# A change to a kernel

A Trainium2 kernel in raw Bass. Each change is traced through the code before it is run; then its result is given, and at the end why.

## The inputs

From the reference program:

~~~python
kernel_name = 'mk_adj_preln_d2_adj_r2_e2e5a5'
~~~

The reference program's inputs, by name, type and shape:

~~~text
x: float32 [32, 256, 128]
adj: float32 [256, 256]
L0_gnn_W1: float32 [128, 128]
L0_gnn_b1: float32 [128]
L0_gnn_W2: float32 [128, 128]
L0_gnn_b2: float32 [128]
L1_gnn_Wg0: float32 [128, 128]
L1_gnn_bg0: float32 [128]
L1_gnn_Wg1: float32 [128, 128]
L1_gnn_bg1: float32 [128]
L1_gnn_Wih: float32 [4, 512, 128]
L1_gnn_Whh: float32 [4, 512, 128]
L1_gnn_bih: float32 [4, 512]
L1_gnn_bhh: float32 [4, 512]
~~~

## The kernel

This version passes the check below. Parts that the changes do not touch are left out, as marked.

~~~python
from contextlib import ExitStack
import concourse.bass as bass
from concourse import mybir
F32 = mybir.dt.float32
BF16 = mybir.dt.bfloat16
ALU = mybir.AluOpType
ACT = mybir.ActivationFunctionType
AX = mybir.AxisListType
P = 128
TINY = 1e-30
E2_MIN = 1e-20
SEED = 1e-15
BIG = 1e15
MINOR_MIN = 1e-25
EPS = 1e-5
N_SKIP = 4
GATE = {"i": 0, "f": 1, "g": 2, "o": 3}
def gnn_kernel(nc, x, adj, W1, b1, W2, b2, Wg0, bg0, Wg1, bg1, Wih, Whh, bih, bhh, out):
    BATCH, N, D = x.shape
    NB = N // P
    K = N - 1
    WIDE_STEPS = P - 1
    CH = 16
    STEPS = N // 2
    ROWS = P // 2
    LANES = N // ROWS
    NCH = STEPS // CH
    WIDTH = (64, 128, 64)
    PTS = max(WIDTH)
    FINE = PTS // LANES
    SPAN = 4.0
    SWEEPS = len(WIDTH)
    CUTS = N // 16 - 1
    PAIRS = BATCH // 2
    GROUPS = BATCH // 4
    SLOTS = 4
    PHASE = {p: [(p, t, None) for t in range(p)] for p in range(2, N_SKIP + 1)}
    PHASE[1] = [(1, 0, 0), (1, 0, 1)]
    SETS = PAIRS // SLOTS
    UNITS = []
# ... lines 41 to 45 left out
    NU = len(UNITS)
    SUM_AT = (4, 70, 72, 138, 142)
    W3 = N // 3
    SIX = ((W3 + 1) // 2, W3 // 2)
    assert D == P and NB == 2
    with ExitStack() as ctx:
        def sb(name, shape, dt=F32):
            return ctx.enter_context(nc.sbuf_tensor(name, shape, dt))
        def sem(name):
            return ctx.enter_context(nc.semaphore(name))
        bank = [ctx.enter_context(nc.psum_tensor(f"bank{i}", [P, 512], F32)) for i in range(8)]
        ident = sb("ident", [P, NB, N]); below = sb("below", [P, NB, N]); ones = sb("ones", [P, P])
        grid = sb("grid", [P, WIDTH[0]]); fine = sb("fine", [P, FINE])
        tau_row = sb("tau_row", [P, LANES, 2, ROWS]); tau_col = sb("tau_col", [P, LANES])
# ... lines 60 to 62 left out
        X = sb("X", [P, NB, BATCH, D])
        H = sb("H", [P, NB, BATCH, D])
        O = sb("O", [P, NB, BATCH, D])
# ... lines 66 to 76 left out
        A = sb("A", [P, NB, N]); V = sb("V", [P, NB, N]); tmp = sb("tmp", [P, NB, N])
# ... lines 78 to 80 left out
        NG = sb("NG", [P, N, 2]); RC = sb("RC", [P, N, 2]); sh = sb("sh", [P, N])
        junk2 = sb("junk2", [P, 2, N])
        y = sb("y", [P, 2]); ym = sb("ym", [P, 2]); tm = sb("tm", [P, 2]); pc = sb("pc", [P, 2]); ncp = sb("ncp", [P, 2])
        xm = sb("xm", [P, 2]); cx = sb("cx", [P, 2]); zc = sb("zc", [P, 2]); sy = sb("sy", [P, 2]); yb = sb("yb", [P, 2]); vt = sb("vt", [P, 2])
        gqn = sb("gqn", [P, 1]); kc = sb("kc", [P, 1]); wk = sb("wk", [P, 1])
        Vh = sb("Vh", [P, NB, N]); VT = sb("VT", [P, NB, N]); sc = sb("sc", [P, N])
        Gs = sb("Gs", [P, NB, N]); Pm = sb("Pm", [P, NB, N]); PmT = sb("PmT", [P, NB, N])
        RT = sb("RT", [P, NB, N]); MT = sb("MT", [P, NB, N]); Rm = sb("Rm", [P, NB, N])
        o_rows = O[:].rearrange("p b a d -> p (b a d)").rearrange("p (r n) -> p r n", n=N)
        RVT, QT, Yn, IP = (o_rows[:, i:i + 2] for i in (24, 26, 28, 30))
        QTp = PmT
        dbc = sb("dbc", [P, N]); ne2 = sb("ne2", [P, N + 1])
        gl = sb("gl", [P, N]); gh = sb("gh", [P, N]); off = sb("off", [P, N]); bnd = sb("bnd", [P, 8])
        lam = sb("lam", [P, PTS]); pa = sb("pa", [P, PTS]); pm = sb("pm", [P, PTS]); pr = sb("pr", [P, PTS])
        sgn = sb("sgn", [P, CH + 1, PTS], BF16); chg = sb("chg", [P, CH, PTS], BF16)
        unit_row = ones[:, 0:PTS]
        shift_sum = sb("shift_sum", [P, PTS + 1])
        R = o_rows[:, 18:22].rearrange("p r n -> p (r n)").rearrange("p (b k j) -> p b k j", b=NB, j=2)
        poly = o_rows[:, 0:9].rearrange("p r (i w) -> p (r i) w", w=PTS)
        ind0, ind1 = (o_rows[:, i:i + 2].rearrange("p r n -> p (r n)") for i in (10, 12))
        down = o_rows[:, 14:15].rearrange("p r (i w) -> p (r i) w", w=PTS)
        mid = o_rows[:, 15:18].rearrange("p r (i w) -> p (r i) w", w=PTS)
        cnt = sb("cnt", [P, LANES]); lo = sb("lo", [P, LANES]); junk3 = sb("junk3", [P, LANES, 64]); lamj = sb("lamj", [P, 2])
        dl4, q4, r4, gam, delta, aa, bb, zl, zr = (o_rows[:, i:j] for i, j in (
            (0, 4), (4, 8), (8, 12), (12, 14), (14, 16), (16, 18), (18, 20), (20, 22), (22, 24)))
        gmin = sb("gmin", [P, 2]); z = sb("z", [P, 2, N]); ssq = sb("ssq", [P, 2]); zn = sb("zn", [P, 2]); rn = sb("rn", [P, 2])
        nn4 = o_rows[:, 12:16]
        SEGS = 4 * (N // CH)
        uv = o_rows[:, 16:25].rearrange("p r n -> p (r n)")[:, 0:SEGS * 2 * (CH + 2)].rearrange("p (c e i) -> p c e i", e=2, i=CH + 2)
        vt_flat, pm_flat = (m[:].rearrange("p b n -> p (b n)") for m in (VT, Pm))
        seg = vt_flat[:, 0:4 * SEGS].rearrange("p (c o e) -> p c o e", o=2, e=2)
        term1 = vt_flat[:, 4 * SEGS:8 * SEGS].rearrange("p (h c e) -> p h c e", h=2, e=2)
        term0 = pm_flat[:, 0:2 * SEGS].rearrange("p (c e) -> p c e", e=2)
        lead = pm_flat[:, 2 * SEGS:4 * SEGS].rearrange("p (q c e) -> p q c e", q=4, e=2)
        segm = pm_flat[:, 4 * SEGS:5 * SEGS]
        prod = sb("prod", [P, 4, 2, 2]); lmag = sb("lmag", [P, 4, 2]); lmax = sb("lmax", [P, 4])
        rec = Wl[:].rearrange("p i k g d -> p (i k g d)")[:, 2048:2048 + 4 * (N // CH) * (CH + 1)].rearrange("p (q c i) -> p q c i", q=4, i=CH + 1)
        nbs = drow
        Zk, U, UT = Gs, A, V
        cut = {n: sb(f"cut_{n}", [P, 2, CUTS]) for n in ("e", "sg", "t", "a", "b", "g", "ok", "st", "w")}
        b16 = sb("b16", [P, 2, 16]); b32 = sb("b32", [P, 2, 8]); b64 = sb("b64", [P, 2, 4]); b128 = sb("b128", [P, 2, 2])
        pick = sb("pick", [P, 2, 8]); sig = sb("sig", [P, 2]); s1 = sb("s1", [P, 2]); s2 = sb("s2", [P, 2])
        w_rows = Wl[:].rearrange("p i k g d -> p (i k g d)").rearrange("p (r n) -> p r n", n=512)
        aggs, hid = w_rows[:, 0:2], w_rows[:, 2:4]
        b2bc = sb("b2bc", [P, D]); bg0m = sb("bg0m", [P, NB, D]); bg1m = sb("bg1m", [P, N])
        bg1row = sb("bg1row", [1, D])
        third = Wl[:].rearrange("p i k g d -> p (i k g d)")[:, 0:2 * 3 * 2 * SLOTS * W3].rearrange("p (e t a w) -> p e t a w", e=2, t=3, a=2 * SLOTS)
        HT = O[:].rearrange("p b a d -> p (b a d)").rearrange("p (a n) -> p a n", n=N)
        h_rows = H[:].rearrange("p b a d -> p (b a d)").rearrange("p (r n) -> p r n", n=N)
        gates = h_rows[:, 0:4 * SLOTS].rearrange("p (q g) n -> p q g n", g=4)
        cell, hst, ig, tc = (h_rows[:, (4 + i) * SLOTS:(5 + i) * SLOTS] for i in range(4))
        S = {n: sem(n) for n in """x_in adj_in w_in b_in lw_in consts dve_link colsum deg_rdy root0 diag_rdy drow_rdy lap_rdy
            lt_rdy adjT_rdy adjT_cp wlt_ps wlt_cp biases
            x_ready xrow_ready sig_ready root_ready g1_ready y_part y01_ready y0_ready y1_ready half_ready pb_ready p_ready c_ready
            xm_ready ym_ready vt_ready v_ready kc_ready ncp_ready sy_ready yb_ready t_ready s_ready prow_ready cx_ready gq_ready w_ready z_ready upd0 upd1 s_hist d0_ready seed_rdy half_upd
            ln_sum ln_mean ln_var ln_root ln_rstd ln_shift ln_norm
            wy_act wy_pool wy_pe poly_half sgn_ready chg_ready sweep_ps sweep_used ends_in ends_ps down_cp loc_in loc_ps sgn_carry
            z_norm z_root z_signed zt_ps zt_cp u_ps u_cp
            hT_ps hT_cp hw_ps hw_cp l0_agg l0_hids l1_y_ps l1_z_ps l0_o l0_os l0_y l0_x ln2_stats ln2_root ln2_norm ln2_relu
            l1_agg l1_aggs l1_y l1_ys l1_agg2 l1_agg2s l1_z l1_zs bgm_ps
            third_rdy gate_ps gate_act cell_rdy tanh_rdy h_rdy ig_rdy tr_ps out_add out_dma""".split()}
        block = ctx.enter_context(nc.Block())
        def halves(t):
            return t.rearrange("p (b n) -> p b n", b=NB)
        def window(c, p, t, part):
            if part is not None:
                return HT[:, 2 * c + part:2 * c + part + 1, :]
            if p == 2:
                return HT[:, 2 * c:2 * c + 2, t * P:(t + 1) * P]
            if p == 3:
                q = c % SLOTS
                return third[:, c // SLOTS % 2, t, 2 * q:2 * q + 2, :]
            o = (t % 2) * P
            return HT[:, 2 * c:2 * c + 2, o + t // 2:o + P:2]
        def sixth(rows, t, s):
            r, i = (3 * s + t) % 2, (3 * s + t) // 2
            return HT[:, rows, r * P + i:r * P + i + 3 * (SIX[s] - 1) + 1:3]
        def gate_at(p, q, i):
            n = 256 if p == 1 else 2 * (N // p)
            if p == 4:
                return bank[2 * q][:, n * i:n * (i + 1)]
            return bank[2 * q + i // 2][:, 256 * (i % 2):256 * (i % 2) + n]
        @block.sync
        def _(sp):
            sp.dma_start(adj_sb[:], adj.rearrange("(b p) n -> p b n", p=P)).then_inc(S["adj_in"], 16)
            xv = x.rearrange("a (p b) d -> p b a d", b=NB)
            for b in range(NB):
                sp.dma_start(X[:, b], xv[:, b]).then_inc(S["x_in"], 16)
            for t, w in ((W1s, W1), (W2s, W2), (Wg0s, Wg0), (Wg1s, Wg1)):
                sp.dma_start(t[:], w).then_inc(S["w_in"], 16)
            for i, w in enumerate((Wih, Whh)):
                sp.dma_start(Wl[:, i], w.rearrange("k (g p) d -> p k g d", p=P)).then_inc(S["lw_in"], 16)
            with nc.allow_non_contiguous_dma(reason="bias columns"):
                for i, w in enumerate((b1, bg1)):
                    sp.dma_start(bias_col[:, i:i + 1], w.rearrange("(p o) -> p o", o=1)).then_inc(S["b_in"], 16)
                for i, w in enumerate((b2, bg0)):
                    sp.dma_start(bias_row[:, i, :], w.rearrange("(o d) -> o d", o=1)).then_inc(S["b_in"], 16)
                sp.dma_start(bg1row[:], bg1.rearrange("(o d) -> o d", o=1)).then_inc(S["b_in"], 16)
                for i, w in enumerate((bih, bhh)):
                    sp.dma_start(gate_in[:, i], w.rearrange("k (g p) -> p k g", p=P)).then_inc(S["b_in"], 16)
            ov = out.rearrange("a (p b) d -> p b a d", b=NB)
            for c in range(PAIRS):
                sp.wait_ge(S["out_add"], c + 1)
                for b in range(NB):
                    sp.dma_start(ov[:, b, 2 * c:2 * c + 2], X[:, b, 2 * c:2 * c + 2]).then_inc(S["out_dma"], 16)
            sp.wait_ge(S["out_dma"], 16 * NB * PAIRS)
        @block.gpsimd
        def _(pool):
            g = nc.gpsimd
            for t, val in ((ident, 0.0), (ones, 1.0), (below, 1.0)):
                g.memset(t[:], val).then_inc(S["consts"], 1)
            pool.wait_ge(S["consts"], 3)
            g.affine_select(out=ident[:], in_=ident[:], compare_op=ALU.not_equal, fill=1.0, base=0,
                            pattern=[[P, NB], [-1, N]], channel_multiplier=1).then_inc(S["consts"], 1)
            g.affine_select(out=below[:], in_=below[:], compare_op=ALU.is_gt, fill=0.0, base=0,
                            pattern=[[P, NB], [-1, N]], channel_multiplier=1).then_inc(S["consts"], 1)
            for t, val in ((NG, 0.0), (RC, -1.0), (V, 0.0), (sgn, 1.0)):
                g.memset(t[:], val).then_inc(S["consts"], 1)
            g.memset(eps_col[:], EPS).then_inc(S["consts"], 1)
            g.iota(fine[:], pattern=[[1, FINE]], base=0, channel_multiplier=0, allow_small_or_imprecise_dtypes=True).then_inc(S["consts"], 1)
            g.iota(tau_row[:], pattern=[[2 * ROWS, LANES], [0, 2], [2, ROWS]], base=1 - N, channel_multiplier=0, allow_small_or_imprecise_dtypes=True).then_inc(S["consts"], 1)
            for i, o in enumerate((0, ROWS)):
                pool.wait_ge(S["consts"], 12 + 2 * i)
                g.iota(grid[o:o + ROWS], pattern=[[1, WIDTH[0]]], base=0, channel_multiplier=WIDTH[0], allow_small_or_imprecise_dtypes=True).then_inc(S["consts"], 1)
                pool.wait_ge(S["consts"], 13 + 2 * i)
                g.iota(tau_col[o:o + ROWS], pattern=[[2 * ROWS, LANES]], base=1 - N, channel_multiplier=2, allow_small_or_imprecise_dtypes=True).then_inc(S["consts"], 1)
            pool.wait_ge(S["consts"], 16)
            for o in range(2):
# ... lines 209 to 213 left out
            for k in range(K):
                c0 = k + 1
                b0 = 0 if k < P - 1 else 1
                w = 2 - b0
                pb = NG[:, k, 0:1]
                x, bs = R[:, b0:2, k, 0], slice(b0, 2)
                last = k + 1 == K
                pool.wait_ge(S["x_ready"], k + 1)
                if not last:
                    g.tensor_tensor(xm[:, bs], x, below[:, bs, c0], ALU.mult).then_inc(S["xm_ready"], 1)
                    pool.wait_ge(S["y1_ready"], k + 1)
                    if b0 == 0:
                        pool.wait_ge(S["y0_ready"], k + 1)
                    g.tensor_tensor(ym[:, bs], y[:, bs], below[:, bs, c0], ALU.mult).then_inc(S["ym_ready"], 1)
                    pool.wait_ge(S["pb_ready"], k + 1)
                    g.tensor_tensor(sy[:, bs], tmp[:, bs, c0 + 1], pb.to_broadcast([P, w]), ALU.mult).then_inc(S["sy_ready"], 1)
                    pool.wait_ge(S["sy_ready"], k + 1)
                    g.tensor_tensor(yb[:, bs], ym[:, bs], sy[:, bs], ALU.add).then_inc(S["yb_ready"], 1)
                    pool.wait_ge(S["yb_ready"], k + 1)
                    pool.wait_ge(S["c_ready"], k + 1)
                    g.tensor_tensor(tm[:, bs], yb[:, bs], RC[:, k, 0:1].to_broadcast([P, w]), ALU.mult).then_inc(S["t_ready"], 1)
                    g.tensor_tensor(kc[:], pb, RC[:, k, 1:2], ALU.mult).then_inc(S["kc_ready"], 1)
                else:
                    pool.wait_ge(S["pb_ready"], k + 1)
                if k:
                    pool.wait_ge(S["v_ready"], k)
                g.tensor_tensor(vt[:, bs], ident[:, bs, c0], pb.to_broadcast([P, w]), ALU.mult).then_inc(S["vt_ready"], 1)
                pool.wait_ge(S["vt_ready"], k + 1)
                g.tensor_tensor(V[:, bs, k], x, vt[:, bs], ALU.subtract).then_inc(S["v_ready"], 1)
                if k == SUM_AT[3] + 1:
                    pool.wait_ge(S["ln_rstd"], 1)
                    g.tensor_tensor(shift[:], nmean[:], rstd[:], ALU.mult).then_inc(S["ln_shift"], 1)
            def wy(i):
                act, me = S["wy_act"], S["wy_pool"]
                if i == 0:
                    pool.wait_ge(act, 1)
                    pool.wait_ge(S["v_ready"], K)
                    for b in range(NB):
                        ins = g.tensor_tensor(Vh[:, b], V[:, b], sc[:], ALU.mult)
# ... lines 253 to 257 left out
                elif i == 2:
                    pool.wait_ge(act, 4)
                    g.tensor_tensor(RT[:], ident[:], PmT[:], ALU.subtract).then_inc(me, 1)
                    g.tensor_tensor(MT[:], ident[:], PmT[:], ALU.add).then_inc(me, 1)
                elif i < 17 and i % 2 == 1:
# ... lines 263 to 287 left out
        def _(act):
# ... lines 289 to 295 left out
            def norm1(k):
                for first, what in zip(SUM_AT, ("sum", "mean", "var", "root", "norm")):
                    n = k - first
                    if not 0 <= n < (NB * BATCH if what in ("sum", "var", "norm") else 1):
                        continue
                    b, i = divmod(n, BATCH)
# ... lines 302 to 319 left out
            for k in range(K):
                c0 = k + 1
                bs = slice(0 if k < P - 1 else 1, 2)
                last = k + 1 == K
                act.wait_ge(S["sig_ready"], k + 1)
                a(root[:], bank[0][:, 0:1], ACT.Sqrt, scale=4.0).then_inc(S["root_ready"], 1)
                if not last:
                    act.wait_ge(S["p_ready"], k + 1)
                    act.wait_ge(S["c_ready"], k + 1)
                    a(ncp[:, bs], pc[:, bs], ACT.Identity, scale=RC[:, k, 1:2]).then_inc(S["ncp_ready"], 1)
                act.wait_ge(S["s_ready" if last else "gq_ready"], k + 1)
                a(sh[:, k:k + 1], bank[7 if k % 2 == 0 else 1][:, 0:1], ACT.Copy).then_inc(S["s_hist"], 1)
                norm1(k)
            act.wait_ge(S["c_ready"], K)
            a(sc[:], RC[:, :, 1], ACT.Sqrt, scale=-1.0).then_inc(S["wy_act"], 1)
            def evac(dst, src, scale=1.0):
                a(dst[:], halves(bank[src][:]), ACT.Copy, scale=scale).then_inc(S["wy_act"], 1)
# ... lines 337 to 446 left out
        def _(pe):
            mm = nc.tensor.matmul
            idf = ident[:, 0, 0:P]
            def mm256(dst, L, R):
                for m in range(NB):
                    for b in range(NB):
                        last = mm(bank[dst][:, m * N:(m + 1) * N], L[:, b, m * P:(m + 1) * P], R[:, b, :], start=(b == 0), stop=(b == 1))
                return last
            def tr256(dst, src):
                for b in range(NB):
                    for j in range(NB):
                        last = nc.tensor.transpose(bank[dst][:, j * N + b * P:j * N + (b + 1) * P], src[:, b, j * P:(j + 1) * P], idf)
                return last
# ... lines 460 to 474 left out
            tr256(2, A).then_inc(S["lt_rdy"], 1)
            pe.wait_ge(S["half_upd"], 1)
            pe.wait_ge(S["consts"], 22)
            mm(bank[2][:, 0:1], ident[:, 0, 0:1].to_broadcast([P, P]), A[:, 0, 0:1], start=True, stop=True).then_inc(S["d0_ready"], 1)
            for k in range(K):
                c0 = k + 1
                bl = (0, 1) if k < P - 1 else (1,)
                last = k + 1 == K
# ... lines 483 to 490 left out
                if k < P - 1:
                    if k:
                        pe.wait_ge(S["upd1"], k)
                    mm(bank[6][:, 0:1], A[:, 1, 0:P], R[:, 1, k, 0:1], start=True, stop=True).then_inc(S["y01_ready"], 1)
                if k >= 2:
                    pe.wait_ge(S["s_hist"], k - 1)
                pe.wait_ge(S["y1_ready"], k + 1)
                ins = mm(sb_[:, 0:2], y[:, 1:2].to_broadcast([P, P]), R[:, 1, k, :], start=True, stop=(k >= P - 1))
                if k < P - 1:
                    pe.wait_ge(S["y0_ready"], k + 1)
                    ins = mm(sb_[:, 0:2], y[:, 0:1].to_broadcast([P, P]), R[:, 0, k, :], start=False, stop=True)
                ins.then_inc(S["s_ready"], 1)
                if not last:
                    pe.wait_ge(S["p_ready"], k + 1)
                    for b in bl:
                        ins = nc.tensor.transpose(bank[5][:, b * P:(b + 1) * P], pc[:, b:b + 1].to_broadcast([P, P]), idf)
                    ins.then_inc(S["prow_ready"], 1)
            def wy(i):
                act, pool, me = S["wy_act"], S["wy_pool"], S["wy_pe"]
# ... lines 510 to 542 left out
            for s in range(SWEEPS):
# ... lines 544 to 567 left out
                for o in range(2):
                    last = mm(bank[6 + o][:, 0:2 * w], sel[:, o].rearrange("p a r -> p (a r)"), poly[:, 0:2, 0:w], start=True, stop=True)
                last.then_inc(S["ends_ps"], 1)
                if s == 0:
                    pe.wait_ge(S["loc_in"], 1)
                    for j in range(LANES):
                        mm(bank[7][:, j * P:j * P + w + 1], ind0[0:ROWS, j * P:(j + 1) * P], shift_sum[0:ROWS, 0:w + 1], start=True, stop=True)
                        last = mm(bank[7][:, j * P + w + 1:j * P + w + 2], ind1[0:ROWS, j * P:(j + 1) * P], ones[0:ROWS, 0:1], start=True, stop=True)
                    last.then_inc(S["loc_ps"], 1)
            pe.wait_ge(S["ln_norm"], NB * BATCH)
# ... lines 578 to 580 left out
            for c in range(PAIRS + 1):
# ... lines 582 to 587 left out
                if c >= 1:
# ... lines 589 to 592 left out
                    for j in range(4):
                        last = mm(bank[4 + e % 2][:, j * P:(j + 1) * P], aggs[:, e % 2, j * P:(j + 1) * P], W1s[:], start=True, stop=True)
                    last.then_inc(S["hw_ps"], 1)
            pe.wait_ge(S["hw_cp"], PAIRS)
            pe.wait_ge(S["w_in"], 64)
            pe.wait_ge(S["b_in"], 16 * 7)
            pe.wait_ge(S["down_cp"], SWEEPS)
            mm(bank[6][:, 0:D], ones[0:1, :], bias_row[:, 0, :], start=True, stop=True)
            for b in range(NB):
                last = mm(bank[6][0:1, N:2 * N], ones[:, 0:1], adjT[:, b, :], start=(b == 0), stop=(b == 1))
            last.then_inc(S["bgm_ps"], 1)
            pe.wait_ge(S["biases"], 2)
            for b in range(NB):
                mm(bank[5][:, b * P:(b + 1) * P], rowsum_T[:, b * P:(b + 1) * P], bias_row[:, 1, :], start=True, stop=True)
            mm(bank[5][:, N:2 * N], bg1row[:], rowsum_T[:], start=True, stop=True).then_inc(S["bgm_ps"], 1)
            pe.wait_ge(S["z_signed"], 1)
            for j in range(2):
# ... lines 610 to 616 left out
            def aggregate(dst, c, M):
                for a_ in range(2):
                    for b in range(NB):
                        last = mm(bank[dst][:, a_ * N:(a_ + 1) * N], H[:, b, 2 * c + a_, :], M[:, b, :], start=(b == 0), stop=(b == 1))
                return last
            pe.wait_ge(S["u_cp"], 1)
            pe.wait_ge(S["biases"], 3)
            for c in range(PAIRS + 2):
# ... lines 625 to 628 left out
                if 1 <= c <= PAIRS:
# ... lines 630 to 633 left out
                    for j in range(4):
                        last = mm(bank[4 + e % 2][:, j * P:(j + 1) * P], hid[:, e % 2, j * P:(j + 1) * P], W2s[:], start=True, stop=True)
                    last.then_inc(S["l0_o"], 1)
                if c >= 3 and c % 2:
# ... lines 638 to 647 left out
            for c in range(PAIRS + 1):
# ... lines 649 to 653 left out
                if c >= 1:
# ... lines 655 to 658 left out
                    for j in range(4):
                        last = mm(bank[2 + e % 2][:, j * P:(j + 1) * P], aggs[:, e % 2, j * P:(j + 1) * P], Wg0s[:], start=True, stop=True)
                    last.then_inc(S["l1_y_ps"], 1)
            for c in range(PAIRS + 1):
# ... lines 663 to 667 left out
                if c >= 1:
                    e = c - 1
                    pe.wait_ge(S["l1_agg2s"], e + 1)
                    if e >= 2:
                        pe.wait_ge(S["l1_zs"], e - 1)
                    mm(bank[6 + e % 2][:], Wg1s[:], aggs[:, e % 2], start=True, stop=True).then_inc(S["l1_z_ps"], 1)
            def give_back(c, dst):
                for a_ in range(2):
                    for b in range(NB):
                        last = nc.tensor.transpose(bank[dst][:, (b * 2 + a_) * P:(b * 2 + a_ + 1) * P], HT[:, 2 * c + a_, b * P:(b + 1) * P], idf)
                last.then_inc(S["tr_ps"], 1)
            pe.wait_ge(S["wlt_cp"], 8)
            for u, (gr, (p, t, part), q) in enumerate(UNITS):
# ... lines 681 to 692 left out
                for gt in ("f", "i", "g", "o"):
                    if gt == "f" and t == 0:
                        continue
                    i = GATE[gt]
                    last = mm(gate_at(p, q, i), WlT[:, 0, p - 1, i, :], window(c, p, t, part), start=True, stop=(t == 0))
                    if t:
                        last = mm(gate_at(p, q, i), WlT[:, 1, p - 1, i, :], hst[:, q, 0:n], start=False, stop=True)
                last.then_inc(S["gate_ps"], 1)
                if (p, t) == (4, 1) and gr:
# ... lines 702 to 708 left out
        def _(dve):
            v = nc.vector
            n_link = [0]
            def link(ins):
                n_link[0] += 1
                ins.then_inc(S["dve_link"], 1)
                dve.wait_ge(S["dve_link"], n_link[0])
            def mark(ins):
                n_link[0] += 1
                return ins.then_inc(S["dve_link"], 1)
# ... lines 719 to 721 left out
            link(v.tensor_reduce(rs[:], adj_sb[:], AX.X, ALU.add))
            link(tt(tmp[:], adj_sb[:], ident[:], ALU.mult))
            link(v.tensor_reduce(dg[:], tmp[:], AX.X, ALU.add))
            link(tt(rs[:], rs[:], dg[:], ALU.subtract))
            dve.wait_ge(S["colsum"], 1)
            link(tt(deg[:], rs[:], bank[0][:, 0:2], ALU.add))
            link(ts(pos[:], deg[:], 0.0, None, ALU.is_gt))
            link(ts(rs[:], deg[:], 1.0, None, ALU.mult))
            ts(deg[:], deg[:], TINY, None, ALU.max).then_inc(S["deg_rdy"], 1)
            dve.wait_ge(S["root0"], 1)
            link(v.reciprocal(dinv[:], sq[:]))
            link(tt(dinv[:], dinv[:], pos[:], ALU.mult))
            for b in range(NB):
                ins = ts(tmp[:, b], ident[:, b], dinv[:, b:b + 1], None, ALU.mult)
            ins.then_inc(S["diag_rdy"], 1)
            dve.wait_ge(S["drow_rdy"], 1)
            link(v.tensor_copy(drow[:], bank[1][:, 0:N]))
            ts(tmp[:], ident[:], SEED, None, ALU.mult).then_inc(S["seed_rdy"], 1)
            for b in range(NB):
                link(stt(out=A[:, b], in0=ident[:, b], scalar=rs[:, b:b + 1], in1=adj_sb[:, b], op0=ALU.mult, op1=ALU.subtract))
                ins = stt(out=A[:, b], in0=A[:, b], scalar=dinv[:, b:b + 1], in1=drow[:], op0=ALU.mult, op1=ALU.mult)
            ins.then_inc(S["lap_rdy"], 1)
            dve.wait_ge(S["lt_rdy"], 1)
            link(tt(A[:], A[:], halves(bank[2][:]), ALU.add))
            ts(A[:], A[:], 0.5, None, ALU.mult).then_inc(S["half_upd"], 1)
            dve.wait_ge(S["half_upd"], 1)
            dve.wait_ge(S["consts"], 22)
            link(tt(R[:, :, 0, 0], A[:, :, 0], below[:, :, 0], ALU.mult))
            dve.wait_ge(S["seed_rdy"], 1)
            tt(R[:, :, 0, 0], R[:, :, 0, 0], tmp[:, :, 1], ALU.add).then_inc(S["x_ready"], 1)
            for k in range(K):
                c0 = k + 1
                b0 = 0 if k < P - 1 else 1
                bl, bs, w = range(b0, 2), slice(b0, 2), 2 - b0
                last = k + 1 == K
                xb, sb_ = bank[4 - k % 2], bank[7 if k % 2 == 0 else 1]
                x0, s_, y0_ = xb[:, c0:c0 + 1], sb_[:, 0:1], sb_[:, 1:2]
                sigma = bank[0][:, 0:1]
                pb, prn, nc_ = NG[:, k, 0:1], RC[:, k, 0:1], RC[:, k, 1:2]
                dve.wait_ge(S["xrow_ready"], k + 1)
                ts(half[:], x0, 0.0, 0.5, ALU.is_lt, ALU.subtract).then_inc(S["half_ready"], 1)
                for b in reversed(bl):
                    e = P if b == 0 else N
                    if k:
                        dve.wait_ge(S["upd1" if b else "upd0"], k)
                    v.tensor_tensor_reduce(out=junk2[:, b, c0:e], in0=A[:, b, c0:e], in1=xb[:, c0:e], scale=1.0, scalar=0.0,
                                           op0=ALU.mult, op1=ALU.add, accum_out=y[:, b:b + 1]).then_inc(S["y1_ready" if b else "y_part"], 1)
                if k == SUM_AT[3] + 1:
                    dve.wait_ge(S["ln_root"], 1)
                    v.reciprocal(rstd[:], rstd[:]).then_inc(S["ln_rstd"], 1)
                dve.wait_ge(S["half_ready"], k + 1)
                dve.wait_ge(S["root_ready"], k + 1)
                tt(pb, root[:], half[:], ALU.mult).then_inc(S["pb_ready"], 1)
                if b0 == 0:
                    dve.wait_ge(S["pb_ready"], k + 1)
                    stt(out=NG[:, k, 1:2], in0=pb, scalar=x0, in1=sigma, op0=ALU.mult, op1=ALU.subtract).then_inc(S["g1_ready"], 1)
                    dve.wait_ge(S["y01_ready"], k + 1)
                    stt(out=y[:, 0:1], in0=bank[6][:, 0:1], scalar=below[:, 0, k:k + 1], in1=y[:, 0:1], op0=ALU.mult, op1=ALU.add).then_inc(S["y0_ready"], 1)
                    dve.wait_ge(S["y0_ready"], k + 1)
                    stt(out=pc[:, bs], in0=A[:, bs, c0], scalar=pb, in1=y[:, bs], op0=ALU.mult, op1=ALU.subtract, reverse1=True).then_inc(S["p_ready"], 1)
                else:
                    dve.wait_ge(S["pb_ready"], k + 1)
                    if not last:
                        stt(out=pc[:, bs], in0=A[:, bs, c0], scalar=pb, in1=y[:, bs], op0=ALU.mult, op1=ALU.subtract, reverse1=True).then_inc(S["p_ready"], 1)
                    stt(out=NG[:, k, 1:2], in0=pb, scalar=x0, in1=sigma, op0=ALU.mult, op1=ALU.subtract).then_inc(S["g1_ready"], 1)
                    dve.wait_ge(S["g1_ready"], k + 1)
                v.reciprocal(RC[:, k, :], NG[:, k, :]).then_inc(S["c_ready"], 1)
                if last:
                    break
                dve.wait_ge(S["xm_ready"], k + 1)
                dve.wait_ge(S["c_ready"], k + 1)
                tt(cx[:, bs], xm[:, bs], nc_.to_broadcast([P, w]), ALU.mult).then_inc(S["cx_ready"], 1)
                dve.wait_ge(S["s_ready"], k + 1)
                stt(out=gqn[:], in0=prn, scalar=s_, in1=y0_, op0=ALU.mult, op1=ALU.subtract, reverse1=True).then_inc(S["gq_ready"], 1)
                dve.wait_ge(S["t_ready"], k + 1)
                dve.wait_ge(S["gq_ready"], k + 1)
                stt(out=R[:, bs, k + 1, 0], in0=cx[:, bs], scalar=gqn[:], in1=tm[:, bs], op0=ALU.mult, op1=ALU.subtract, reverse1=True).then_inc(S["x_ready"], 1)
                todo = [b for b in reversed(bl) if c0 + 1 < (P if b == 0 else N)]
                dve.wait_ge(S["kc_ready"], k + 1)
                dve.wait_ge(S["prow_ready"], k + 1)
                stt(out=wk[:], in0=bank[5][:, c0:c0 + 1], scalar=gqn[:], in1=kc[:], op0=ALU.add, op1=ALU.mult).then_inc(S["w_ready"], 1)
                for b in todo:
                    e = P if b == 0 else N
                    stt(out=A[:, b, c0 + 1:e], in0=bank[5][:, c0 + 1:e], scalar=cx[:, b:b + 1], in1=A[:, b, c0 + 1:e], op0=ALU.mult, op1=ALU.add)
                dve.wait_ge(S["ncp_ready"], k + 1)
                dve.wait_ge(S["w_ready"], k + 1)
                stt(out=zc[:, bs], in0=cx[:, bs], scalar=wk[:], in1=ncp[:, bs], op0=ALU.mult, op1=ALU.subtract, reverse1=True).then_inc(S["z_ready"], 1)
                dve.wait_ge(S["z_ready"], k + 1)
                for b in todo:
                    e = P if b == 0 else N
                    stt(out=A[:, b, c0 + 1:e], in0=xb[:, c0 + 1:e], scalar=zc[:, b:b + 1], in1=A[:, b, c0 + 1:e], op0=ALU.mult, op1=ALU.add).then_inc(S["upd1" if b else "upd0"], 1)
            dve.wait_ge(S["c_ready"], K)
            dve.wait_ge(S["s_hist"], K)
            dve.wait_ge(S["d0_ready"], 1)
            pbs, rnb2 = NG[:, :, 0], junk2[:, 0]
            v.tensor_copy(dbc[:, 0:1], bank[2][:, 0:1])
            tt(rnb2, RC[:, :, 0], RC[:, :, 0], ALU.mult)
            stt(out=ne2[:, 1:N + 1], in0=pbs, scalar=-1.0, in1=pbs, op0=ALU.mult, op1=ALU.mult)
            v.memset(ne2[:, 0:1], 0.0)
            link(stt(out=off[:], in0=pbs, scalar=-1.0, in1=pbs, op0=ALU.mult, op1=ALU.max))
            link(tt(dbc[:, 1:N], sh[:, 0:K], rnb2[:, 0:K], ALU.mult))
            link(ts(ne2[:, 1:N], ne2[:, 1:N], -E2_MIN, None, ALU.min))
            link(tt(gh[:], dbc[:], off[:], ALU.add))
            link(tt(gl[:], dbc[:], off[:], ALU.subtract))
            link(tt(gh[:, 1:N], gh[:, 1:N], off[:, 0:N - 1], ALU.add))
            link(tt(gl[:, 1:N], gl[:, 1:N], off[:, 0:N - 1], ALU.subtract))
            link(v.tensor_reduce(bnd[:, 0:1], gh[:], AX.X, ALU.max))
            link(v.tensor_reduce(bnd[:, 1:2], gl[:], AX.X, ALU.min))
            link(tt(bnd[:, 2:3], bnd[:, 0:1], bnd[:, 1:2], ALU.subtract))
            link(ts(bnd[:, 2:3], bnd[:, 2:3], 1e-6, None, ALU.max))
            link(ts(bnd[:, 2:3], bnd[:, 2:3], 1.0 / SPAN, None, ALU.mult))
            link(v.reciprocal(bnd[:, 7:8], bnd[:, 2:3]))
            link(ts(bnd[:, 3:4], bnd[:, 1:2], bnd[:, 7:8], -0.005 * SPAN, ALU.mult, ALU.add))
            link(v.memset(bnd[:, 4:5], 1.01 * SPAN / (ROWS * WIDTH[0])))
            step = bnd[:, 4:5]
            link(stt(out=bnd[:, 5:6], in0=bnd[:, 1:2], scalar=-1.0, in1=bnd[:, 0:1], op0=ALU.mult, op1=ALU.max))
            link(ts(bnd[:, 5:6], bnd[:, 5:6], bnd[:, 7:8], 8 * 2.0 ** -24, ALU.mult, ALU.mult))
            v.tensor_copy(dbh[0:ROWS], dbc[0:ROWS, 0:STEPS])
            v.tensor_copy(dbh[ROWS:P], dbc[ROWS:P, N - 1:N - 1 - STEPS:-1])
            v.tensor_copy(neh[0:ROWS], ne2[0:ROWS, 0:STEPS])
            link(v.tensor_copy(neh[ROWS:P], ne2[ROWS:P, N:N - STEPS:-1]))
            link(ts(dbh[:], dbh[:], bnd[:, 7:8], None, ALU.mult))
            link(ts(neh[:], neh[:], bnd[:, 7:8], bnd[:, 7:8], ALU.mult, ALU.mult))
            link(ts(e2mid[:], ne2[:, STEPS:STEPS + 1], bnd[:, 7:8], bnd[:, 7:8], ALU.mult, ALU.mult))
            def changes(n, w):
                dve.wait_ge(S["sgn_ready"], n + 1)
                if n % 2 == 0 and n:
                    dve.wait_ge(S["sgn_carry"], n // 2)
                if n >= 2:
                    dve.wait_ge(S["sweep_ps"], n - 1)
                o = 8 * (n % 2)
                tt(chg[:, o:o + 8, 0:w], sgn[:, o + 1:o + 9, 0:w], sgn[:, o:o + 8, 0:w], ALU.mult).then_inc(S["chg_ready"], 1)
            for s in range(SWEEPS):
                w = WIDTH[s]
                if s == 0:
                    link(ts(lam[:, 0:w], grid[:], step, bnd[:, 3:4], ALU.mult, ALU.add))
                else:
                    f = w // LANES
                    link(ts(step, step, 1.0 / f, None, ALU.mult))
                    for j in range(LANES):
                        ins = ts(lam[:, j * f:(j + 1) * f], fine[:, 0:f], step, lo[:, j:j + 1], ALU.mult, ALU.add)
# ... lines 863 to 866 left out
                for c in range(NCH):
                    u = s * NCH + c
                    for i in range(CH):
# ... lines 870 to 874 left out
                        if i % 8 == 4 and (c or i > 8):
                            changes(2 * u + i // 8 - 1, w)
                        link(stt(out=pa[:, 0:w], in0=lam[:, 0:w], scalar=dbh[:, k:k + 1], in1=poly[:, i + 1, 0:w], op0=ALU.subtract, op1=ALU.mult))
                        ins = stt(out=poly[:, i + 2, 0:w], in0=poly[:, i, 0:w], scalar=neh[:, k:k + 1], in1=pa[:, 0:w], op0=ALU.mult, op1=ALU.add)
                        if i % 8 < 7:
# ... lines 880 to 883 left out
                    if c % 2 == 0:
                        link(v.tensor_copy(poly[:, 0:2, 0:w], poly[:, CH:CH + 2, 0:w]))
                        continue
                    x0, x1 = poly[:, CH, 0:w], poly[:, CH + 1, 0:w]
                    stt(out=pm[:, 0:w], in0=x0, scalar=-1.0, in1=x0, op0=ALU.mult, op1=ALU.max)
                    link(stt(out=pr[:, 0:w], in0=x1, scalar=-1.0, in1=x1, op0=ALU.mult, op1=ALU.max))
                    link(stt(out=pm[:, 0:w], in0=pm[:, 0:w], scalar=TINY, in1=pr[:, 0:w], op0=ALU.max, op1=ALU.max))
                    link(v.reciprocal(pr[:, 0:w], pm[:, 0:w]))
                    tt(poly[:, 0, 0:w], x0, pr[:, 0:w], ALU.mult)
                    ins = tt(poly[:, 1, 0:w], x1, pr[:, 0:w], ALU.mult)
                    if c + 1 < NCH:
# ... lines 895 to 897 left out
                dve.wait_ge(S["down_cp"], s + 1)
                x0, x1, y0, y1 = down[:, 0, 0:w], down[:, 1, 0:w], bank[7][:, 0:w], bank[7][:, w:2 * w]
                m0, m1, m2, m3, m4 = (mid[:, i, 0:w] for i in range(5))
                tt(m0, x0, y0, ALU.mult)
                tt(m1, x1, y1, ALU.mult)
                tt(m2, x0, y1, ALU.mult)
                link(tt(m3, x0, x1, ALU.mult))
                link(stt(out=m4, in0=m0, scalar=e2mid[:], in1=m1, op0=ALU.mult, op1=ALU.add))
                link(tt(m0, m4, m2, ALU.mult))
                link(ts(m1, m0, 0.0, 2.0, ALU.is_gt, ALU.mult))
                link(ts(m2, m3, 0.0, 2.0, ALU.is_gt, ALU.mult))
                link(tt(m3, m1, m2, ALU.subtract))
                dve.wait_ge(S["sweep_ps"], 2 * (s + 1) * NCH)
                v.tensor_reduce(shift_sum[:, 0:w], bank[0][:].rearrange("p (g i) -> p i g", i=w), AX.X, ALU.add).then_inc(S["sweep_used"], 1)
                dve.wait_ge(S["sweep_used"], s + 1)
                link(tt(shift_sum[:, 0:w], shift_sum[:, 0:w], m3, ALU.add))
                if s == 0:
# ... lines 915 to 917 left out
                    link(ts(ind0, tau, shift_sum[:, 0:1], None, ALU.is_gt))
                    tt(ind0, ind0, ind1, ALU.subtract).then_inc(S["loc_in"], 1)
                    dve.wait_ge(S["loc_ps"], 1)
                    for j in range(LANES):
# ... lines 922 to 937 left out
            for j in range(2):
                ts(dl4[:, j], dbc[:], lamj[:, j:j + 1], inv, ALU.subtract, ALU.mult)
                ts(dl4[:, 2 + j], dbc[:, ::-1], lamj[:, j:j + 1], inv, ALU.subtract, ALU.mult)
            link(ts(nbs[:], NG[:, :, 0], inv, -1.0, ALU.mult, ALU.mult))
            for j in range(2):
                ts(nn4[:, j], ne2[:, 0:N], inv, inv, ALU.mult, ALU.mult)
# ... lines 944 to 950 left out
            def wide(m, i):
                return m[:, :, i:i + 1].to_broadcast([P, SEGS, 2])
# ... lines 953 to 996 left out
            qb, rb = q4[:, 2:4, ::-1], r4[:, 2:4, ::-1]
            link(tt(gam[:], q4[:, 0:2], dl4[:, 0:2], ALU.subtract))
            link(tt(gam[:], gam[:], qb, ALU.add))
            link(tt(gam[:], gam[:], gam[:], ALU.mult))
# ... lines 1001 to 1012 left out
            link(tt(z[:], zr[:], zl[:], ALU.add))
            link(tt(z[:], z[:], delta[:], ALU.subtract))
            for j in range(2):
                ins = v.tensor_tensor_reduce(out=junk2[:, j], in0=z[:, j], in1=z[:, j], scale=1.0, scalar=0.0, op0=ALU.mult, op1=ALU.add, accum_out=ssq[:, j:j + 1])
# ... lines 1017 to 1033 left out
            link(tt(t_, sg_, z[:, :, 16:256:16], ALU.mult))
            link(tt(t_, t_, z[:, :, at], ALU.subtract))
            link(tt(a_, q4[:, 0:2, at], e_, ALU.subtract))
            link(tt(b_, q4[:, 2:4, 15:240:16][:, :, ::-1], e_, ALU.subtract))
            link(v.reciprocal(g_, a_))
            link(ts(g_, g_, BIG, -BIG, ALU.min, ALU.max))
# ... lines 1040 to 1068 left out
            def norm2(gr):
                dve.wait_ge(S["ln2_root"], gr + 1)
                link(v.reciprocal(stats2[:, :, 4 * gr:4 * gr + 4, 0], rstd2[:, :, 4 * gr:4 * gr + 4]))
                for i in range(4 * gr, 4 * gr + 4):
                    for b in range(NB):
                        ins = ts(H[:, b, i], X[:, b, i], mv2[:, b, i, 0:1], stats2[:, b, i, 0:1], ALU.subtract, ALU.mult)
                    if i % 2:
                        ins.then_inc(S["ln2_norm"], 1)
# ... lines 1077 to 1109 left out
            def hidden(w):
# ... lines 1111 to 1121 left out
                elif t == p - 1:
                    dst = window(c, p, t, part)
                    a2 = 1 if part is not None else 2
                    tt(dst, og.rearrange("p (a w) -> p a w", a=a2), th.rearrange("p (a w) -> p a w", a=a2), ALU.mult).then_inc(S["h_rdy"], 1)
                else:
                    tt(hst[:, q, 0:n], og, th, ALU.mult).then_inc(S["h_rdy"], 1)
            def residual(c, src):
                dve.wait_ge(S["tr_ps"], c + 1)
                xs = X[:, :, 2 * c:2 * c + 2, :]
                tt(xs, xs, bank[src][:].rearrange("p (b a d) -> p b a d", a=2, b=NB), ALU.add).then_inc(S["out_add"], 1)
# ... lines 1132 to 1152 left out
_INS = ['x', 'adj', 'L0_gnn_W1', 'L0_gnn_b1', 'L0_gnn_W2', 'L0_gnn_b2', 'L1_gnn_Wg0', 'L1_gnn_bg0', 'L1_gnn_Wg1', 'L1_gnn_bg1',
        'L1_gnn_Wih', 'L1_gnn_Whh', 'L1_gnn_bih', 'L1_gnn_bhh']
def kernel(**inputs):
# ... lines 1156 to 1160 left out
    for name in _INS:
        a = np.ascontiguousarray(inputs[name])
        arrays[f"in_{name}"] = a
        args.append(nc.dram_tensor(f"in_{name}", a.shape, mybir.dt.from_np(a.dtype), kind="ExternalInput").ap())
    args.append(nc.dram_tensor("out_0", inputs["x"].shape, F32, kind="ExternalOutput").ap())
# ... lines 1166 to 1169 left out
~~~

## The check

Each version is built for the chip and then run in the instruction-level simulator with its race detector on. The run must end, and the outputs must be finite and agree with the reference within bounds. A version can fail by a data race, a semaphore race, a deadlock, NaN or inf, wrong values, a read of memory that it has not written, or a refusal by the build. The simulator fills memory that was never written with NaN and refuses most reads of bytes that still belong to an earlier tile. The race detector takes semaphore waits and drains, with what follows from them, as order. Queue order serves between TensorE's matmuls and transposes, except in the row-tile case below; on another engine it does not order a compute instruction's write after an earlier compute instruction's read, whatever the distance. It also counts as data races, when nothing orders them, two engines on one PSUM bank and 32-partition quadrant, reads included; two matmuls from different row tiles of one tiling mode into one bank and quadrant; and two Pool instructions in which different Q7 cores both read or both write the same 16 partitions, the cores being counted from each operand's start partition. A wait on an engine's compute instruction covers its earlier compute instructions. Most reads of SBUF or PSUM bytes last written under another tensor's name are refused, padding included.

## Change 1, to the kernel above

~~~diff
--- before.py
+++ after.py
@@ -132,7 +132,7 @@
         S = {n: sem(n) for n in """x_in adj_in w_in b_in lw_in consts dve_link colsum deg_rdy root0 diag_rdy drow_rdy lap_rdy
             lt_rdy adjT_rdy adjT_cp wlt_ps wlt_cp biases
             x_ready xrow_ready sig_ready root_ready g1_ready y_part y01_ready y0_ready y1_ready half_ready pb_ready p_ready c_ready
-            xm_ready ym_ready vt_ready v_ready kc_ready ncp_ready sy_ready yb_ready t_ready s_ready prow_ready cx_ready gq_ready w_ready z_ready upd0 upd1 s_hist d0_ready seed_rdy half_upd
+            xm_ready ym_ready vt_ready v_ready kc_ready ncp_ready sy_ready yb_ready t_ready s_ready prow_ready cx_ready gq_ready w_ready z_ready add0 add1 upd0 upd1 s_hist d0_ready seed_rdy half_upd
             ln_sum ln_mean ln_var ln_root ln_rstd ln_shift ln_norm
             wy_act wy_pool wy_pe poly_half sgn_ready chg_ready sweep_ps sweep_used ends_in ends_ps down_cp loc_in loc_ps sgn_carry
             z_norm z_root z_signed zt_ps zt_cp u_ps u_cp
@@ -769,26 +769,25 @@
                 if k == SUM_AT[3] + 1:
                     dve.wait_ge(S["ln_root"], 1)
                     v.reciprocal(rstd[:], rstd[:]).then_inc(S["ln_rstd"], 1)
+                if b0 == 0:
+                    dve.wait_ge(S["y_part"], k + 1)
+                    dve.wait_ge(S["y01_ready"], k + 1)
+                    stt(out=y[:, 0:1], in0=bank[6][:, 0:1], scalar=below[:, 0, k:k + 1], in1=y[:, 0:1], op0=ALU.mult, op1=ALU.add).then_inc(S["y0_ready"], 1)
                 dve.wait_ge(S["half_ready"], k + 1)
                 dve.wait_ge(S["root_ready"], k + 1)
                 tt(pb, root[:], half[:], ALU.mult).then_inc(S["pb_ready"], 1)
-                if b0 == 0:
-                    dve.wait_ge(S["pb_ready"], k + 1)
-                    stt(out=NG[:, k, 1:2], in0=pb, scalar=x0, in1=sigma, op0=ALU.mult, op1=ALU.subtract).then_inc(S["g1_ready"], 1)
-                    dve.wait_ge(S["y01_ready"], k + 1)
-                    stt(out=y[:, 0:1], in0=bank[6][:, 0:1], scalar=below[:, 0, k:k + 1], in1=y[:, 0:1], op0=ALU.mult, op1=ALU.add).then_inc(S["y0_ready"], 1)
-                    dve.wait_ge(S["y0_ready"], k + 1)
+                if not last:
+                    dve.wait_ge(S["xm_ready"], k + 1)
+                dve.wait_ge(S["pb_ready"], k + 1)
+                stt(out=NG[:, k, 1:2], in0=pb, scalar=x0, in1=sigma, op0=ALU.mult, op1=ALU.subtract).then_inc(S["g1_ready"], 1)
+                if not last:
+                    if b0 == 0:
+                        dve.wait_ge(S["y0_ready"], k + 1)
                     stt(out=pc[:, bs], in0=A[:, bs, c0], scalar=pb, in1=y[:, bs], op0=ALU.mult, op1=ALU.subtract, reverse1=True).then_inc(S["p_ready"], 1)
-                else:
-                    dve.wait_ge(S["pb_ready"], k + 1)
-                    if not last:
-                        stt(out=pc[:, bs], in0=A[:, bs, c0], scalar=pb, in1=y[:, bs], op0=ALU.mult, op1=ALU.subtract, reverse1=True).then_inc(S["p_ready"], 1)
-                    stt(out=NG[:, k, 1:2], in0=pb, scalar=x0, in1=sigma, op0=ALU.mult, op1=ALU.subtract).then_inc(S["g1_ready"], 1)
-                    dve.wait_ge(S["g1_ready"], k + 1)
+                dve.wait_ge(S["g1_ready"], k + 1)
                 v.reciprocal(RC[:, k, :], NG[:, k, :]).then_inc(S["c_ready"], 1)
                 if last:
                     break
-                dve.wait_ge(S["xm_ready"], k + 1)
                 dve.wait_ge(S["c_ready"], k + 1)
                 tt(cx[:, bs], xm[:, bs], nc_.to_broadcast([P, w]), ALU.mult).then_inc(S["cx_ready"], 1)
                 dve.wait_ge(S["s_ready"], k + 1)
@@ -800,15 +799,19 @@
                 dve.wait_ge(S["kc_ready"], k + 1)
                 dve.wait_ge(S["prow_ready"], k + 1)
                 stt(out=wk[:], in0=bank[5][:, c0:c0 + 1], scalar=gqn[:], in1=kc[:], op0=ALU.add, op1=ALU.mult).then_inc(S["w_ready"], 1)
-                for b in todo:
+                for b in reversed(range(2)):
                     e = P if b == 0 else N
-                    stt(out=A[:, b, c0 + 1:e], in0=bank[5][:, c0 + 1:e], scalar=cx[:, b:b + 1], in1=A[:, b, c0 + 1:e], op0=ALU.mult, op1=ALU.add)
-                dve.wait_ge(S["ncp_ready"], k + 1)
-                dve.wait_ge(S["w_ready"], k + 1)
-                stt(out=zc[:, bs], in0=cx[:, bs], scalar=wk[:], in1=ncp[:, bs], op0=ALU.mult, op1=ALU.subtract, reverse1=True).then_inc(S["z_ready"], 1)
+                    if b in todo:
+                        stt(out=A[:, b, c0 + 1:e], in0=bank[5][:, c0 + 1:e], scalar=cx[:, b:b + 1], in1=A[:, b, c0 + 1:e], op0=ALU.mult, op1=ALU.add).then_inc(S["add1" if b else "add0"], 1)
+                    if b == 1:
+                        dve.wait_ge(S["ncp_ready"], k + 1)
+                        dve.wait_ge(S["w_ready"], k + 1)
+                        stt(out=zc[:, bs], in0=cx[:, bs], scalar=wk[:], in1=ncp[:, bs], op0=ALU.mult, op1=ALU.subtract, reverse1=True).then_inc(S["z_ready"], 1)
                 dve.wait_ge(S["z_ready"], k + 1)
                 for b in todo:
                     e = P if b == 0 else N
+                    if b == 0:
+                        dve.wait_ge(S["add0"], k + 1)
                     stt(out=A[:, b, c0 + 1:e], in0=xb[:, c0 + 1:e], scalar=zc[:, b:b + 1], in1=A[:, b, c0 + 1:e], op0=ALU.mult, op1=ALU.add).then_inc(S["upd1" if b else "upd0"], 1)
             dve.wait_ge(S["c_ready"], K)
             dve.wait_ge(S["s_hist"], K)
~~~

### Trace

1. The diff, in order:
 - Two semaphore names, add0 and add1, enter `S`.
 - The y[:, 0:1] completion (bank 6, `below`, y) moves ahead of the pb product and gains waits on y_part.
 - The xm_ready wait moves from before cx to before NG[:, k, 1:2].
 - The two branches merge: NG write, pc write, a g1_ready wait, then the reciprocal into RC. For k >= 127 the NG and pc writes swap order.
 - The first rank-one A update splits: b=1 (inc add1), zc, b=0 (inc add0). The second b=0 update waits on add0.

2. Semaphores. The printed list comes to roughly 130 names with the two new ones. The Trainium skill's architecture overview gives 256 per NeuronCore; some are reserved, but there is room.

3. The earlier y completion. Is the value written by the reduction visible? At b=0 the reduction incs y_part, since `S["y1_ready" if b else "y_part"]`. It runs once per k for k = 0..126. At k=0 the wait is for 1, at k=60 for 61, at k=126 for 127; the counts match. The b=1 reduction precedes it and is covered too. The old text relied on the pb_ready wait, which also followed both reductions, so the new y_part wait stands in for it.
 The VectorE page warns that program order does not make a same-engine read-after-write safe; here the y_part wait sits directly before the read.

4. Bank 6. `mm(bank[6][:, 0:1], A[:, 1, 0:P], ...)` incs y01_ready once per k < 127, and DVE waits for k+1. The next write of bank 6 at k+1 needs upd1 >= k+1, whose increment comes later in DVE's iteration k, past a wait on y0_ready. Reading bank 6 earlier therefore meets no PE write.

5. Could waiting for y01 before pb close a cycle? The printed PE waits ahead of that matmul ask for upd1 >= k, from the previous iteration. Lines 483 to 490 of PE are left out, so what stands before it there is not seen. x_ready k+1, xrow_ready and sig_ready come from earlier work. ACT's root needs only sig_ready. PE's `s` matmuls, which need y0_ready, stand after y01. No printed wait on pb, g1 or p of iteration k precedes y01, so no cycle forms.

6. Concurrent users of y. PE reads y[:, 1:2] after y1_ready, while the moved instruction writes column 0 only. PE reads column 0 after `pe.wait_ge(S["y0_ready"], k + 1)`. Pool's ym waits for y1_ready and, while b0 is 0, y0_ready. Both see the completed value.

7. The xm wait. Pool at k: x_ready >= k+1, then xm. Before that, in its k-1 trip, it needs pb_ready k, c_ready k, v_ready k-1 and the like, all from the previous DVE trip. At k=139 Pool waits for ln_rstd after its V instruction; DVE issues that reciprocal before the xm wait of the same trip. The following trip, k=140, is then free.
 At k=254 the DVE wait is skipped and Pool makes no xm, matching `if not last` on both sides. xm_ready reaches 254 at k=253, where DVE asks for 254. The wait still precedes cx, so cx reads finished data.

8. NG and RC. The NG write follows the pb_ready wait and reads bank 0 and xb, as before; ACT's read of bank 0 is behind root_ready, which DVE waited on before pb. Is NG[:, k, 1:2] finished when the reciprocal reads it? In the old k < 127 path the y0_ready wait covered it, and that coverage is now gone. `dve.wait_ge(S["g1_ready"], k + 1)` replaces it; g1_ready is incremented once in every k, 0 to 254. Column 0 is covered by pb_ready.

9. pc. It needs y complete, pb complete and A[:, bs, c0]. For k < 127 the y0_ready wait is present; for k >= 127 the pb_ready wait covers the b=1 reduction. A is covered by the upd waits before the reductions: upd0 has 126 increments (k = 0..125), enough for k=126; upd1 has 254, enough for k=254.
 Overwriting the previous pc: DVE waited in trip k-1 for prow_ready k and ncp_ready k, so PE and ACT had finished reading it. The swap of NG and pc at k >= 127 matters only to someone who took g1_ready as proof of pc. The printed readers of pc, PE and ACT, wait on p_ready.

10. The split update, k=0: c0=1, todo is [1, 0]. add1 on A[:, 1, 2:256], the zc write, then add0 on A[:, 0, 2:128]. The z_ready wait covers zc and the earlier add1, so the second b=1 update is ordered. It does not cover add0, issued after zc; is A[:, 0] then read too soon? `dve.wait_ge(S["add0"], k + 1)` stands before the b=0 update. At k=60 it asks for 61 of 61.
 At k=125 todo still has 0, since 127 < 128, and asks for 126. At k=126, c0+1=128 drops b=0: no add0, no upd0, no wait. At k=253, add1 works on A[:, 1, 255:256] and b=0 is absent. zc is issued at b=1 on every non-last k, so z_ready keeps reaching k+1.

11. Operands of the split. cx was finished by the gq_ready wait, gq being issued after cx. bank 5 is behind prow_ready. zc waits for ncp_ready and w_ready as before. add0 now reads bank 5 after zc; could PE overwrite that bank? PE's next transposes need p_ready k+2, and that pc instruction follows DVE's wait on pb_ready k+2, which covers add0. The same wait protects cx, zc, wk and gqn against being rewritten while an older read runs.

12. Writes over A against other engines. PE reads A[:, 1, 0:P] only in the y01 matmul, and DVE has waited on y01_ready in the same trip. DVE's own reads of A in the reductions and pc precede the pb_ready, g1_ready or c_ready waits, so the updates are ordered after them. Other writers: Pool's next xm, tm and kc need x_ready k+2 or c_ready k+2, both past this trip's reads; ACT's next ncp needs p_ready k+2.

13. Values. Each A block receives the same two additions in the same order, and y, pc and RC use the same formulas, so results should be unchanged. All operand placements are the ones used before.

14. Weighing: the change reorders independent DVE work and adds the waits each move calls for. The riskiest new access is the second A[:, 0] update, since add0 now falls after zc; it is closed by `dve.wait_ge(S["add0"], k + 1)`. Next is the reciprocal, closed by the g1_ready wait. norm1 is partly left out, but its place and waits are untouched. The forecast is a pass.

Verdict before the run: it passes the check (chance of passing: 95 in 100).

### Result

The version passed the check. It also gave the right result on a Trainium2 chip.

## Why change 1 passed

A near version failed with a data race:

~~~text
RaceCondition: Single-core race (core 0)
READ(A) without proper synchronization with prior op WRITE(A) which is DVE instruction #39, but this READ is only synchronized with DVE instructions through #38.
Prior Instruction I-13826 : DVE TensorScalarPtr out=[dt.float32@A_set+2:[[512, 128], [1, 126]]] in=[dt.float32@bank5_set+2:[[512, 128], [1, 126]], dt.float32@cx_set:[[2, 128], [1, 1]], dt.float32@A_set+2:[[512, 128], [1, 126]]] op0=AluOpType.mult reverse0=False op1=AluOpType.add reverse1=False apply_transpose=False is_tensor_scalar_addr=False is_scalar_tensor_tensor=True is_tensor_tensor_scan=False negate_second_output=False 
[cut]
~~~

From that version to this one:

~~~diff
--- before.py
+++ after.py
@@ -133,5 +133,5 @@
             lt_rdy adjT_rdy adjT_cp wlt_ps wlt_cp biases
             x_ready xrow_ready sig_ready root_ready g1_ready y_part y01_ready y0_ready y1_ready half_ready pb_ready p_ready c_ready
-            xm_ready ym_ready vt_ready v_ready kc_ready ncp_ready sy_ready yb_ready t_ready s_ready prow_ready cx_ready gq_ready w_ready z_ready upd0 upd1 s_hist d0_ready seed_rdy half_upd
+            xm_ready ym_ready vt_ready v_ready kc_ready ncp_ready sy_ready yb_ready t_ready s_ready prow_ready cx_ready gq_ready w_ready z_ready add0 add1 upd0 upd1 s_hist d0_ready seed_rdy half_upd
             ln_sum ln_mean ln_var ln_root ln_rstd ln_shift ln_norm
             wy_act wy_pool wy_pe poly_half sgn_ready chg_ready sweep_ps sweep_used ends_in ends_ps down_cp loc_in loc_ps sgn_carry
@@ -803,5 +803,5 @@
                     e = P if b == 0 else N
                     if b in todo:
-                        stt(out=A[:, b, c0 + 1:e], in0=bank[5][:, c0 + 1:e], scalar=cx[:, b:b + 1], in1=A[:, b, c0 + 1:e], op0=ALU.mult, op1=ALU.add)
+                        stt(out=A[:, b, c0 + 1:e], in0=bank[5][:, c0 + 1:e], scalar=cx[:, b:b + 1], in1=A[:, b, c0 + 1:e], op0=ALU.mult, op1=ALU.add).then_inc(S["add1" if b else "add0"], 1)
                     if b == 1:
                         dve.wait_ge(S["ncp_ready"], k + 1)
@@ -811,4 +811,6 @@
                 for b in todo:
                     e = P if b == 0 else N
+                    if b == 0:
+                        dve.wait_ge(S["add0"], k + 1)
                     stt(out=A[:, b, c0 + 1:e], in0=xb[:, c0 + 1:e], scalar=zc[:, b:b + 1], in1=A[:, b, c0 + 1:e], op0=ALU.mult, op1=ALU.add).then_inc(S["upd1" if b else "upd0"], 1)
             dve.wait_ge(S["c_ready"], K)
~~~

The easiest place to break was block 0 of `A`. In the old kernel both `bank[5]` updates were issued before `zc`, so `dve.wait_ge(S["z_ready"], k + 1)` covered both, because a wait on an engine's compute instruction covers its earlier compute instructions. After the change the order is block 1, `zc`, block 0, and that wait no longer reaches the block 0 update. The line `dve.wait_ge(S["add0"], k + 1)` closes the gap before the second update reads `A[:, 0]`. `add0` counts 1 to 126 over k = 0 to 125, exactly the trips on which block 0 is updated.

The near version lacks that increment and wait. Its message names a write at `A_set+2` of 126 elements, which is `A[:, 0, 2:128]` at k = 0, as DVE instruction #39, with the read synchronized only through #38. #38 is likely `zc`. The reader is cut from the message; it is likely the second block 0 update.

The deciding rule comes from the check's text and the message: DVE queue order alone does not order this read after the write. The VectorE skill page agrees that program order does not make a same-engine read-after-write safe. This version also gave the right result on the chip; the near version on a chip is not run.

The trace in hindsight. The forecast was right. Step 10 decided it, for the true cause: `add0` is issued after `zc`, so `z_ready` does not cover it.

Step 2, "roughly 130 names": the printed list has 118. Step 7, "all from the previous DVE trip": `v_ready` is incremented by Pool itself. Step 12, "only in the y01 matmul": `tr256(2, A)` also reads `A[:, 1, 0:P]`, before the loop and behind `lt_rdy`.

Steps 5 and 12 rest partly on left-out PE lines. The result settles that no deadlock and no reported race comes from them.

To carry over. When an instruction on VectorE is moved behind the one whose semaphore used to cover it, check each reader of its output for a new wait that reaches it, and count that semaphore over the trips where the instruction exists.
